# A change to a kernel

A Trainium2 kernel in raw Bass. Each change is traced through the code before it is run; then its result is given, and at the end why.

## The inputs

From the reference program:

~~~python
kernel_name = 'mk_prb_d1_jaxref_r8_66ae17'
_drawn_inputs = setup_inputs
def setup_inputs(seed: int=0):
    np.random.seed(seed)
    _w = jnp.asarray
    def _L0_attn_setup():
        import jax, jax.numpy as jnp
        import numpy as np
        HIDDEN = 256
        HEADS = 16
        HEAD_DIM = HIDDEN // HEADS
        NEG = -10000000000.0
        key = jax.random.key(seed)
        k1, k2, k3 = jax.random.split(key, 3)
        x = jax.random.normal(k1, (2, 256, HIDDEN), dtype=jnp.float32)
        w_qkv = jax.random.normal(k2, (HIDDEN, 3 * HIDDEN), dtype=jnp.float32) / np.sqrt(HIDDEN)
        w_out = jax.random.normal(k3, (HIDDEN, HIDDEN), dtype=jnp.float32) / np.sqrt(HIDDEN)
        return {'x': x, 'w_qkv': w_qkv, 'w_out': w_out}
    _L0_attn_in = _L0_attn_setup()
    def _L0_ffn_setup():
        import jax, jax.numpy as jnp
        import numpy as np
        BF16 = jnp.bfloat16
        E4M3 = jnp.float8_e4m3fn
        FEATURES = 256
        HIDDEN = 1024
        B, S = (4, 256)
        def _qdot(x, w, out_dtype=BF16):
            return jnp.dot(x.astype(E4M3), w.astype(E4M3), preferred_element_type=out_dtype)
        key = jax.random.key(seed)
        k1, k2, k3 = jax.random.split(key, 3)
        x = jax.random.normal(k1, (B, S, FEATURES), dtype=BF16)
        w_gating = jax.random.normal(k2, (2, FEATURES, HIDDEN), dtype=jnp.float32) / np.sqrt(FEATURES)
        w_linear = jax.random.normal(k3, (HIDDEN, FEATURES), dtype=jnp.float32) / np.sqrt(HIDDEN)
        return {'x': x, 'w_gating': w_gating, 'w_linear': w_linear}
    _L0_ffn_in = _L0_ffn_setup()
    _d = {'L0_attn_x': _L0_attn_in['x'], 'L0_attn_w_qkv': _L0_attn_in['w_qkv'], 'L0_attn_w_out': _L0_attn_in['w_out'], 'L0_ffn_w_gating': _L0_ffn_in['w_gating'], 'L0_ffn_w_linear': _L0_ffn_in['w_linear']}
    _x0 = _d['L0_attn_x']
    _d['L0_attn_x'] = jax.random.normal(jax.random.fold_in(jax.random.key(seed), 1), (16, 256, 256), dtype=_x0.dtype)
    del _x0
    return _d
def setup_inputs(seed=0):
    import zlib
    import numpy as np
    out = dict(_drawn_inputs(seed))
    spreads = {}
    factors = {}
    for name, (base, spread) in spreads.items():
        noise = np.random.default_rng([zlib.crc32(name.encode()), seed]).standard_normal(out[name].shape)
        drawn = base * np.exp(spread * noise) if base else spread * noise
        out[name] = jnp.asarray(drawn.astype(out[name].dtype))
    for name, factor in factors.items():
        out[name] = (out[name] * factor).astype(out[name].dtype)
    return out
~~~

## The kernel

This version passes the check below. Parts that the changes do not touch are left out, as marked.

~~~python
from contextlib import ExitStack
import concourse.bass as bass
from concourse import mybir
F32 = mybir.dt.float32
F32R = mybir.dt.float32r
BF16 = mybir.dt.bfloat16
FP8 = mybir.dt.float8e4
ALU = mybir.AluOpType
ACT = mybir.ActivationFunctionType
AXIS_X = mybir.AxisListType.X
P = 128
EPS = 1e-5
MASKED = -1e30
def attention_ffn(nc, x, w_qkv, w_out, w_gating, w_linear, out):
    B, S, D = x.shape
    H = 16
    DH = D // H
    HID = w_linear.shape[0]
    KD = D // P
    TILES = B * S // P
    CT = 4
    C = CT * P
    CHUNKS = TILES // CT
    J = HID // P
    QT = S // P
    HG = 4
    PAIRS = H // 2
    UNITS = 6
    NB = 4
    ROW = P // 2 - 1
    WARM_UP = 30
    Q_SCALE = DH ** -0.5
    QLO, QHI, KHI, KLO = range(4)
    x_tiles = x.rearrange("b (t p) d -> p (b t) d", p=P)
    out_tiles = out.rearrange("b (t p) d -> b p t d", p=P)
    xt_store = nc.dram_tensor("xt_store", (B, P, 2 * KD, S), F32, kind="Internal").ap()
    ctx = ExitStack()
    with ctx:
        def sb(name, shape, dt):
            return ctx.enter_context(nc.sbuf_tensor(name, shape, dt))
        def sem(name):
            return ctx.enter_context(nc.semaphore(name))
# ... lines 43 to 49 left out
        wg8 = sb("wg8", [P, 2, KD, HID], FP8)
        wl8 = sb("wl8", [P, J, D], FP8)
        xn = sb("xn", [P, CT, D], F32)
        xt_part = sb("xt_part", [P, 2, KD, C], F32R)
        def xt_home(c):
            return stack[NB - 1][:, 0:PAIRS // 2, :, :].rearrange("p (a k h) z s -> p a k (h z s)", a=2, k=KD) if c == 1 else xt_part
# ... lines 56 to 59 left out
        act8 = [sb("act8", [P, J, C], FP8), act_spare]
# ... lines 61 to 66 left out
        ident = sb("ident", [P, P], F32)
        zeros = sb("zeros", [2 * DH, S], F32)
        causal = sb("causal", [P, QT, P], BF16)
        masked = sb("masked", [P, 3, 512], BF16)
        xs = [sb(f"xs{i}", [P, 2, KD, S], F32R) for i in range(2)]
        qk_part = sb("qk_part", [P, 2, 4, S], F32R)
        v_aug = [sb(f"v_aug{i}", [P, QT, H, 2 * DH], F32) for i in range(3)]
        row_max = sb("row_max", [P, 2, QT, H], F32)
        neg_max = [sb(f"neg_max{i}", [PAIRS, S], F32R) for i in range(2)]
        qk_raw = w_raw[:, 1, :].rearrange("p (g a s) -> p g a s", g=2, a=2)
        y = [w_raw[:, 0, i * QT * D:(i + 1) * QT * D].rearrange("p (t d) -> p t d", t=QT) for i in range(2)]
        r_den = sb("r_den", [P, 2, 2, S // 32], F32)
        o_by_q = wg8[:, :, :, :].rearrange("p g k n -> p (g k n)").bitcast(F32).rearrange("p (u c n) -> p u c n", u=2, c=2)
        ot_raw = xn[:, 2:4, :]
        o_norm = xn[:, 0:2, :]
        ot_part = xt_part[:, :, :, 0:S]
        ps = ctx.enter_context(nc.psum_tensor("ps", [P, 8, 512], F32))
        max_ps, exp_ps, pv_ps, misc = ps[:, 0:3, :], ps[:, 3:5, :], ps[:, 5, :], ps[:, 6:8, :]
        gate_ps, up_ps = [max_ps[:, 0, :], max_ps[:, 1, :]], [max_ps[:, 2, :], pv_ps]
        down_ps = [exp_ps[:, 0, :], exp_ps[:, 1, :]]
        def xt_ps(c, k):
            return exp_ps[:, k, :] if c == 0 else misc[:, k, :]
        x0_in = [sem(f"x0_in{i}") for i in range(2)]
        x_in = [sem(f"x_in{i}") for i in range(CHUNKS - 1)]
        wg_in = [sem(f"wg_in{i}") for i in range(2)]
        wl_in, wq_in = sem("wl_in"), sem("wq_in")
        wg_cast = [sem(f"wg_cast{i}") for i in range(2)]
        wl_cast, wq_scaled, wq_hi_done, wq_split = sem("wl_cast"), sem("wq_scaled"), sem("wq_hi_done"), sem("wq_split")
# ... lines 95 to 109 left out
        neg_done = [sem(f"neg_done{i}") for i in range(2)]
# ... lines 111 to 113 left out
        pv_ready, o_by_q_done = sem("pv_ready"), sem("o_by_q_done")
        den_done, o_norm_done = sem("den_done"), sem("o_norm_done")
        ot_ready, ot_hi, ot_lo, ot_used = sem("ot_ready"), sem("ot_hi"), sem("ot_lo"), sem("ot_used")
        y_done = sem("y_done")
        y_stored = [sem(f"y_stored{i}") for i in range(2)]
        ot_lo_last, out_ready, y_last = sem("ot_lo_last"), sem("out_ready"), sem("y_last")
        def exp_banks(b, n):
            return max_ps[:, 0:2, :] if b == B - 1 and n in (2, 4) else exp_ps
        def pv_bank(b, c):
            return max_ps[:, 2, :] if b == B - 1 and c == 0 else pv_ps
        def maxt_bank(b, c):
            return misc[:, 1, :] if b == B - 1 else misc[:, 1 - c, :]
        def y_bank(b, t):
            return exp_ps[:, t, 0:D] if b == B - 1 else misc[:, 0, t * D:(t + 1) * D]
        def by_batch(b):
            return b < B - 2
        block = ctx.enter_context(nc.Block())
        def at(c, n):
            return isinstance(c, int) and c == n
        def by_head(w, which):
            return w.rearrange("p (g j u d) -> p g u d j", g=2, u=2, d=DH) if which < 2 else w
        def by_row(w, which):
            return w.rearrange("p (g u d j) -> p g u d j", g=2, u=2, d=DH) if which < 2 else w
        def settled(eng):
            eng.nop(nofuse=True)
        def has(b):
            return 0 <= b < B
        @block.sync
        def _(sp):
            def load_x(c, n, done):
                sp.dma_start(xres[:, c * CT:(c + n) * CT, :], x_tiles[:, c * CT:(c + n) * CT, :]).then_inc(done, 16)
            for i in range(2):
                half = slice(i * CT // 2, (i + 1) * CT // 2)
                sp.dma_start(xres[:, half, :], x_tiles[:, half, :]).then_inc(x0_in[i], 16)
            def load_wg(i):
                half = slice(i * HID // 2, (i + 1) * HID // 2)
                sp.dma_start(wg_raw[:, :, :, half].rearrange("p g k n -> p (g k) n"),
                             w_gating.rearrange("g (k p) n -> p (g k) n", p=P)[:, :, half]).then_inc(wg_in[i], 16)
            load_wg(0)
            load_x(1, 1, x_in[0])
# ... lines 154 to 157 left out
            def store_xt(c):
                sp.wait_ge(xt_lo, KD * (c + 1))
                for i in range(C // S):
                    sp.dma_start(xt_store[bass.ds(c * (C // S) + i, 1)].rearrange("b p k s -> (b p) k s"),
                                 xt_home(c)[:, :, :, i * S:(i + 1) * S].rearrange("p a k s -> p (a k) s").bitcast(F32)
                                 ).then_inc(xt_stored, 16)
# ... lines 164 to 167 left out
            for c in range(1, CHUNKS - 3):
# ... lines 169 to 175 left out
                sp.dma_start(stack[c - 1][3:P:4, :, :, :].rearrange("p j a s -> p (j a) s").bitcast(F32),
                             zeros[:, :].unsqueeze(1).broadcast_to([2 * DH, 2 * PAIRS, S])).then_inc(stack_zero, 16)
            sp.wait_ge(stack_zero, 16 * NB)
            for i in range(NB):
# ... lines 180 to 182 left out
            def load_xs(b):
                if b >= 2:
                    sp.wait_ge(v_ready, b - 1)
                if b == 2:
                    sp.wait_ge(xt_stored, 16 * B)
                sp.dma_start(xs[b % 2][:, :, :, :].rearrange("p a k s -> p (a k) s").bitcast(F32),
                             xt_store[b]).then_inc(xs_in[b % 2], 16)
            def fill_stack(b, g):
                sp.wait_ge(qk_lo[g], b + 1)
                if b >= NB:
                    sp.wait_ge(exp_ready, UNITS * (b - NB) + 3 * (g + 1))
                half = slice(4 * g, 4 * g + 4)
                for slot, parts in enumerate((slice(QHI, KLO), slice(QHI, KLO + 1, 2), slice(QLO, KLO, 2))):
                    sp.dma_start(stack[b % NB][slot:P:4, half, :, :].bitcast(F32),
                                 qk_part[:, g, parts, :].bitcast(F32)).then_inc(stacked[g], 16)
            def place_max(b, c):
                sp.wait_ge(neg_done[c], b + 1)
                sp.dma_start(stack[b % NB][ROW:P:64, 4 * c:4 * c + 4, 0, :].bitcast(F32),
                             neg_max[c][:, :].bitcast(F32)).then_inc(neg_in[c], 16)
            def store_y(b):
                if b == B - 1:
                    for t in range(QT):
                        sp.wait_ge(y_last, t + 1)
                        sp.dma_start(out_tiles[b][:, t, :], y[b % 2][:, t, :]).then_inc(y_stored[b % 2], 16)
                else:
                    sp.wait_ge(y_done, b + 1)
                    sp.dma_start(out_tiles[b], y[b % 2][:, :, :]).then_inc(y_stored[b % 2], 16)
# ... lines 210 to 238 left out
        def _(pool):
            chain = [0]
            def link(ins):
                chain[0] += 1
                ins.then_inc(const_step, 1)
                pool.wait_ge(const_step, chain[0])
# ... lines 245 to 251 left out
            def find_rstd(c):
                pool.wait_ge(stats_done, c + 1)
                settled(pool)
                nc.gpsimd.tensor_scalar(var_eps[:], mean_var[:, :, 1], EPS, None, ALU.add).then_inc(eps_added, 1)
                pool.wait_ge(eps_added, c + 1)
                nc.gpsimd.tensor_tensor(rstd[:], var_eps[:], minus_half[:], ALU.pow).then_inc(rstd_done, 1)
            nc.gpsimd.memset(zeros[:, :], 0.0).then_inc(v_ones, 1)
            nc.gpsimd.memset(v_aug[2][:, :, :, :], 1.0).then_inc(v_ones, 1)
            find_rstd(0)
            find_rstd(1)
            def add_ffn(c, i):
                pool.wait_ge(ffn_done, 2 * c + i + 1)
                t = c * CT + 2 * i
                nc.gpsimd.tensor_tensor(xres[:, t:t + 2, :], xres[:, t:t + 2, :], ffn[:, i], ALU.add).then_inc(residual_done, 1)
            def split_qk(b, g):
                pool.wait_ge(qk_hi[g], b + 1)
                nc.gpsimd.tensor_tensor(qk_part[:, g, QLO:KLO + 1:3, :], qk_raw[:, g, :, :], qk_part[:, g, QHI:KLO, :].bitcast(F32),
                                        ALU.subtract).then_inc(qk_lo[g], 1)
            for c in range(CHUNKS):
                if 1 <= c < CHUNKS - 1:
                    pool.wait_ge(xn_done, c + 2)
                if c == 1:
                    pool.wait_ge(wq_in, 32)
                    nc.gpsimd.tensor_scalar(w_raw[:, :, 0:D], w_raw[:, :, 0:D], Q_SCALE, None, ALU.mult).then_inc(wq_scaled, 1)
                if c >= 2:
                    add_ffn(c - 2, 1)
# ... lines 278 to 287 left out
            add_ffn(CHUNKS - 1, 0)
            add_ffn(CHUNKS - 1, 1)
            def mask(b, n):
                pool.wait_ge(exp_done, UNITS * b + n + 1)
                width = P if n % 3 == 0 else 2 * P
                diag = arena[:, n, :, :].rearrange("p e (h q) -> p (e h) q", q=width)[:, :, 0:P]
                nc.gpsimd.affine_select(diag, diag, pattern=[[0, 1024 // width], [1, P]], compare_op=ALU.is_ge, fill=0.0,
                                        base=0, channel_multiplier=-1).then_inc(p_masked[n // 3], 1)
            def split_ot(b, c):
                n = 2 if by_batch(b) else 1
                half = slice(c, c + n)
                pool.wait_ge(ot_hi, 2 * b + c + n)
                nc.gpsimd.tensor_tensor(ot_part[:, 1, half, :], ot_raw[:, half, :], ot_part[:, 0, half, :].bitcast(F32),
                                        ALU.subtract).then_inc(ot_lo, n)
            for s in range(B):
                if has(s - 2):
                    mask(s - 2, 5)
                if has(s - 3):
                    split_ot(s - 3, 0)
                if s >= 1 and has(s + 1):
                    split_qk(s + 1, 0)
                if has(s - 1):
                    mask(s - 1, 1)
                    mask(s - 1, 2)
                if s >= 1 and has(s + 1):
                    split_qk(s + 1, 1)
                if has(s - 1):
                    mask(s - 1, 3)
                    mask(s - 1, 4)
                if s < B - 1:
                    mask(s, 0)
            mask(B - 2, 5)
            split_ot(B - 3, 0)
            for n in range(3):
                mask(B - 1, n)
            split_ot(B - 2, 0)
            for n in range(3, UNITS):
                mask(B - 1, n)
            split_ot(B - 2, 1)
            split_ot(B - 1, 0)
        @block.vector
        def _(dve):
            def tile(c, i):
                return xres[:, bass.ds(c * CT + i, 1), :].rearrange("p a d -> p (a d)")
            def find_stats(c, i):
                if at(c, 0) and i % 2 == 0:
                    dve.wait_ge(x0_in[i // 2], 16)
                elif i == 0:
                    dve.wait_ge(x_in[c - 1], 16)
                ins = nc.vector.bn_stats(stats[:, i, :], tile(c, i))
                if i == CT - 1:
                    ins.then_inc(stats_step, 1)
            def aggregate(c):
                dve.wait_ge(stats_step, c + 1)
                settled(dve)
                for i in range(CT):
                    last = nc.vector.bn_aggr(mean_var[:, i, :], stats[:, i, :])
                last.then_inc(stats_done, 1)
            def normalize(c, i):
                if i == 0:
                    dve.wait_ge(rstd_done, c + 1)
                    if not at(c, 0):
                        dve.wait_ge(xt_ready, KD * c)
                ins = nc.vector.tensor_scalar(xn[:, i, :], tile(c, i), mean_var[:, i, 0:1], rstd[:, i:i + 1],
                                              ALU.subtract, ALU.mult)
                if i == CT - 1:
                    ins.then_inc(xn_done, 1)
            def split_xt(c, k):
                dve.wait_ge(xt_hi, KD * c + k + 1)
                nc.vector.tensor_tensor(xt_home(c)[:, 1, k, :], xt_ps(c, k), xt_home(c)[:, 0, k, :].bitcast(F32),
                                        ALU.subtract).then_inc(xt_lo, 1)
            for i in range(2):
                nc.vector.memset(v_aug[i][:, :, :, :], 1.0).then_inc(v_ones, 1)
            for i in range(CT):
                find_stats(0, i)
            aggregate(0)
            for i in range(CT):
                normalize(0, i)
            dve.wait_ge(wg_in[0], 16)
            for i in range(2):
                cols = slice(i * HID // 4, (i + 1) * HID // 4)
                nc.vector.tensor_copy(wg8[:, :, :, cols], wg_raw[:, :, :, cols], saturate=False).then_inc(wg_cast[0], 1)
            for i in range(CT):
                find_stats(1, i)
            def split_wq(i, k):
                cols = slice(i * D, (i + 1) * D)
                dve.wait_ge(wq_hi_done, KD * i + k + 1)
                nc.vector.tensor_tensor(by_row(wq_part[:, 1, k, cols], i), by_head(w_raw[:, k, cols], i),
                                        by_row(wq_part[:, 0, k, cols].bitcast(F32), i), ALU.subtract).then_inc(wq_split, 1)
            def activate(c, j):
                dve.wait_ge(gelu_done, J * c + j + 1)
                dve.wait_ge(up_ready, J * c + j + 1)
                if c >= 2 and j == 0:
                    dve.wait_ge(down_ready, 2 * (c - 1))
                nc.vector.tensor_tensor(act8[c % 2][:, j, :], up_ps[j % 2], gate[:, j % 2, :], ALU.mult, saturate=False).then_inc(act_done, 1)
            for c in range(CHUNKS):
                for j in range(J):
                    activate(c, j)
                    if c == 0:
                        if j == 0:
                            aggregate(1)
                        if j == 1:
                            half = slice(HID // 2, HID)
                            dve.wait_ge(wg_in[1], 16)
                            nc.vector.tensor_copy(wg8[:, 1, :, half], wg_raw[:, 1, :, half], saturate=False).then_inc(wg_cast[1], 1)
                        if j in (2, 3):
                            normalize(1, 2 * j - 4)
# ... lines 395 to 429 left out
                    if c < CHUNKS - 1 and j in (6, 7):
                        split_xt(c + 1, j - 6)
            def find_max(b, n):
                dve.wait_ge(max_ready, UNITS * b + n + 1)
                if n == 0 and b >= 2:
                    dve.wait_ge(maxt_ready[1], b - 1)
                heads, qt = (4, 0) if n % 3 == 0 else (2, 1)
                width = 512 // heads
                j0 = n // 3 * 4 + (n % 3 - 1) * 2 if qt else n // 3 * 4
                for u in range(2):
                    place = (2 * (UNITS * b + n) + u) % 3
                    for i in range(heads):
                        col = PAIRS * (n // 3) + 4 * u + j0 % 4 + i
                        last = nc.vector.tensor_tensor_reduce(
                            masked[:, place, i * width:(i + 1) * width], max_ps[:, place, i * width:(i + 1) * width],
                            causal[:, 1 - qt:2, :].rearrange("p a k -> p (a k)"), 1.0, -3e38,
                            ALU.add, ALU.max, row_max[:, b % 2, qt, col:col + 1])
                    last.then_inc(max_done, 1)
            def o_to_rows(b, c):
                dve.wait_ge(pv_ready, 2 * b + c + 1)
                if b >= 1:
                    dve.wait_ge(o_norm_done, 2 * b if by_batch(b - 1) else 2 * b - 1 + c)
                nc.vector.transpose(o_by_q[:, :, c, :], pv_bank(b, c).rearrange("p (u n) -> p u n", u=2)).then_inc(o_by_q_done, 1)
            def normalize_o(b, c):
                n = 2 if by_batch(b) else 1
                half = slice(c, c + n)
                done = 2 * b + c + n
                o = o_by_q[:, :, half, :].rearrange("p u c (k e) -> p u (c k) e", e=2 * DH)
                den = r_den[:, :, half, :].rearrange("p u c k -> p u (c k)")
                dve.wait_ge(o_by_q_done, done)
                nc.vector.reciprocal(den, o[:, :, :, DH]).then_inc(den_done, n)
                dve.wait_ge(den_done, done)
                nc.vector.tensor_tensor(o_norm[:, half, :].rearrange("p c (k u d) -> p u (c k) d", u=2, d=DH), o[:, :, :, 0:DH],
                                        den.unsqueeze(3).broadcast_to([P, 2, n * S // 32, DH]), ALU.mult).then_inc(o_norm_done, n)
                dve.wait_ge(o_norm_done, done)
                if b >= 1:
                    dve.wait_ge(ot_lo, done - 2)
                nc.vector.transpose(ot_raw[:, half, :].rearrange("p c s -> p (c s)"),
                                    o_norm[:, half, :].rearrange("p c s -> p (c s)")).then_inc(ot_ready, n)
            def add_x(b):
                dve.wait_ge(ot_used, 2 * b + 2)
                if b >= 2:
                    dve.wait_ge(y_stored[b % 2], 16 * (b // 2))
                nc.vector.tensor_tensor(y[b % 2][:, :, :], misc[:, 0, :].rearrange("p (t d) -> p t d", t=QT),
                                        xres[:, b * QT:(b + 1) * QT, :], ALU.add).then_inc(y_done, 1)
            for s in range(B):
                if has(s - 1):
                    find_max(s - 1, 5)
                if has(s - 2):
                    o_to_rows(s - 2, 0)
                if has(s):
                    find_max(s, 0)
                    find_max(s, 1)
                if has(s):
                    find_max(s, 2)
                if has(s - 2):
                    o_to_rows(s - 2, 1)
                if has(s):
                    find_max(s, 3)
                    find_max(s, 4)
                if has(s - 2):
                    normalize_o(s - 2, 0)
                if has(s - 3):
                    add_x(s - 3)
            find_max(B - 1, 5)
            o_to_rows(B - 2, 0)
            normalize_o(B - 2, 0)
            add_x(B - 3)
            o_to_rows(B - 2, 1)
            normalize_o(B - 2, 1)
            for c in range(2):
                o_to_rows(B - 1, c)
                normalize_o(B - 1, c)
            add_x(B - 2)
            dve.wait_ge(ot_hi, 2 * B)
            nc.vector.tensor_tensor(ot_part[:, 1, 1, :], ot_raw[:, 1, :], ot_part[:, 0, 1, :].bitcast(F32), ALU.subtract).then_inc(ot_lo_last, 1)
            dve.wait_ge(y_stored[1], 16 * (B // 2 - 1))
            for t in range(QT):
                dve.wait_ge(out_ready, t + 1)
                nc.vector.tensor_tensor(y[1][:, t, :], y_bank(B - 1, t), xres[:, (B - 1) * QT + t, :], ALU.add).then_inc(y_last, 1)
        @block.scalar
        def _(act):
            def cast_xt(c, k):
                act.wait_ge(xt_ready, KD * c + k + 1)
                nc.scalar.copy(x8[c % 2][:, k, :], xt_ps(c, k), saturate=False).then_inc(x8_done, 1)
            def round_xt(c, k):
                if c >= 2 and k == 0:
                    act.wait_ge(xt_stored, 16 * (C // S) * c)
                nc.scalar.copy(xt_home(c)[:, 0, k, :], xt_ps(c, k)).then_inc(xt_hi, 1)
            def gelu(c, j):
                act.wait_ge(gate_ready, J * c + j + 1)
                if c >= 1 or j >= 2:
                    act.wait_ge(act_done, J * c + j - 1)
                nc.scalar.activation(gate[:, j % 2, :], gate_ps[j % 2], ACT.Gelu_apprx_tanh).then_inc(gelu_done, 1)
            def copy_ffn(c, i):
                act.wait_ge(down_ready, 2 * c + i + 1)
                if c >= 1:
                    act.wait_ge(residual_done, 2 * c + i - 1)
                nc.scalar.copy(ffn[:, i], down_ps[i].rearrange("p (t d) -> p t d", t=2)).then_inc(ffn_done, 1)
            def round_wq(i, k):
                if i == k == 0:
                    act.wait_ge(wq_scaled, 1)
                cols = slice(i * D, (i + 1) * D)
                nc.scalar.copy(by_row(wq_part[:, 0, k, cols], i), by_head(w_raw[:, k, cols], i)).then_inc(wq_hi_done, 1)
            def copy_qk(b, g):
                act.wait_ge(qk_ready[g], b + 1)
                if b >= 1:
                    act.wait_ge(qk_lo[g], b)
                nc.scalar.copy(qk_raw[:, g, :, :], misc[:, 1, :].rearrange("p (a s) -> p a s", a=2)).then_inc(qk_copied[g], 1)
            def round_qk(b, g):
                act.wait_ge(qk_copied[g], b + 1)
                if b >= 1:
                    act.wait_ge(stacked[g], 48 * b)
                nc.scalar.copy(qk_part[:, g, QHI:KLO, :], qk_raw[:, g, :, :]).then_inc(qk_hi[g], 1)
            def evacuate_v(b):
                act.wait_ge(v_ready, b + 1)
                if b < 3:
                    act.wait_ge(v_ones, 3)
                else:
                    act.wait_ge(pv_ready, 2 * (b - 2))
                nc.scalar.copy(v_aug[b % 3][:, :, :, 0:DH], misc[:, 0, :].rearrange("p (t h d) -> p t h d", t=QT, h=H)).then_inc(v_done, 1)
            def negate_max(b, c):
                act.wait_ge(maxt_ready[c], b + 1)
                if b >= 1:
                    act.wait_ge(neg_in[c], 16 * b)
                nc.scalar.mul(neg_max[c][:, :], maxt_bank(b, c)[0:PAIRS, 0:S], -1.0).then_inc(neg_done[c], 1)
            def exponent(b, n):
                act.wait_ge(exp_ready, UNITS * b + n + 1)
                if b >= 1 and n % 3 == 0:
                    act.wait_ge(pv_ready, 2 * (b - 1) + n // 3 + 1)
                nc.scalar.activation(arena[:, n, :, :], exp_banks(b, n), ACT.Exp).then_inc(exp_done, 1)
            def round_ot(b, c):
                n = 2 if by_batch(b) else 1
                half = slice(c, c + n)
                act.wait_ge(ot_ready, 2 * b + c + n)
                if b == 0:
                    act.wait_ge(xt_stored, 16 * B)
                else:
                    act.wait_ge(ot_used, 2 * b + c + n - 2)
                nc.scalar.copy(ot_part[:, 0, half, :], ot_raw[:, half, :]).then_inc(ot_hi, n)
            act.wait_ge(consts, 1)
            nc.scalar.activation(gate[:, 0, 0:CT], ident[:, 0:CT], ACT.Gelu_apprx_tanh)
            for k in range(KD):
                cast_xt(0, k)
            for c in range(CHUNKS):
                for j in range(J):
                    gelu(c, j)
                    if c == 0 and j in (0, 3):
                        round_xt(0, j // 3)
                    if c == 0 and j in (1, 2):
                        half = slice(HID // 2, HID)
                        act.wait_ge(wg_in[1], 16)
                        nc.scalar.copy(wg8[:, 0, j - 1, half], wg_raw[:, 0, j - 1, half], saturate=False).then_inc(wg_cast[1], 1)
                    if c == 0 and j in (5, 6):
                        cast_xt(1, j - 5)
                    for i in {(0, 3): (0,), (0, 4): (1,), (0, 7): (2, 3)}.get((c, j), ()):
                        rows = slice(2 * i, 2 * i + 2)
                        act.wait_ge(wl_in, 16)
                        nc.scalar.copy(wl8[:, rows, :], wl_raw[:, rows, :], saturate=False).then_inc(wl_cast, 1)
                    if c == 1 and j in (0, 1):
                        round_xt(1, j)
# ... lines 591 to 649 left out
                if has(s - 1):
                    exponent(s - 1, 4)
                if has(s + 1):
                    round_qk(s + 1, 1)
                if has(s - 1):
                    exponent(s - 1, 5)
                if has(s + 2):
                    copy_qk(s + 2, 0)
                if s < B - 1:
                    exponent(s, 0)
                if has(s + 2):
                    round_qk(s + 2, 0)
            round_ot(B - 3, 0)
            exponent(B - 1, 0)
            negate_max(B - 1, 1)
            exponent(B - 1, 1)
            exponent(B - 1, 2)
            round_ot(B - 2, 0)
            for n in range(3, UNITS):
                exponent(B - 1, n)
            round_ot(B - 2, 1)
            for c in range(2):
                round_ot(B - 1, c)
        @block.tensor
        def _(pe):
            def transpose_x(c, k):
                if k == 0:
                    pe.wait_ge(xn_done, c + 1)
                if c >= 2:
                    pe.wait_ge(xt_lo, KD * (c - 1) + k + 1)
                for i in range(CT):
                    last = nc.tensor.transpose(xt_ps(c, k)[:, i * P:(i + 1) * P], xn[:, i, k * P:(k + 1) * P], ident[:])
                last.then_inc(xt_ready, 1)
            def keep_warm(n, bank):
                for i in range(n):
                    nc.tensor.transpose(bank[:, 0:P], ident[:], ident[:])
            def gate_and_up(c, j):
# ... lines 687 to 694 left out
                for k in range(KD):
                    last = nc.tensor.matmul(gate_ps[j % 2], wg8[:, 0, k, j * P:(j + 1) * P], x8[c % 2][:, k, :],
                                            start=(k == 0), stop=(k == KD - 1))
                last.then_inc(gate_ready, 1)
                if c >= 1 or j >= 2:
                    pe.wait_ge(act_done, J * c + j - 1)
                for k in range(KD):
                    last = nc.tensor.matmul(up_ps[j % 2], wg8[:, 1, k, j * P:(j + 1) * P], x8[c % 2][:, k, :],
                                            start=(k == 0), stop=(k == KD - 1))
                last.then_inc(up_ready, 1)
            def down(c, piece):
                i, t, second = piece // 4, piece // 2 % 2, piece % 2
# ... lines 707 to 717 left out
                if piece % 4 == 3:
                    last.then_inc(down_ready, 1)
            TERMS = [(a, z, kt) for a, z in ((0, 0), (0, 1), (1, 0)) for kt in range(KD)]
            def project_qk(b, u):
                if u == 0:
                    pe.wait_ge(xs_in[b % 2], 16 * (b // 2 + 1))
                for s in range(2):
                    col = s * D + u * P
                    for i, (a, z, kt) in enumerate(TERMS):
                        last = nc.tensor.matmul(misc[:, 1, s * S:(s + 1) * S], wq_part[:, a, kt, col:col + P],
                                                xs[b % 2][:, z, kt, :], start=(i == 0), stop=(i == len(TERMS) - 1))
                last.then_inc(qk_ready[u], 1)
            def project_v(b):
                for t in range(QT):
                    for i, (a, z, kt) in enumerate(TERMS):
                        last = nc.tensor.matmul(misc[:, 0, t * D:(t + 1) * D], xs[b % 2][:, z, kt, t * P:(t + 1) * P],
                                                wq_part[:, a, kt, 2 * D:3 * D], start=(i == 0), stop=(i == len(TERMS) - 1))
                last.then_inc(v_ready, 1)
# ... lines 736 to 769 left out
            def max_scores(b, n):
                unit = UNITS * b + n
                st = stack[b % NB]
                if n % 3 == 0:
                    pe.wait_ge(stacked[n // 3], 48 * (b + 1))
                if 2 * unit - 1 >= 1:
                    pe.wait_ge(max_done, 2 * unit - 1)
                heads, qt = (4, 0) if n % 3 == 0 else (2, 1)
                width = 512 // heads
                j0 = n // 3 * 4 + (n % 3 - 1) * 2 if qt else n // 3 * 4
                for i in range(heads):
                    for u in range(2):
                        rows = slice(64 * u, 64 * u + ROW)
                        last = nc.tensor.matmul(max_ps[:, (2 * unit + u) % 3, i * width:(i + 1) * width],
                                                st[rows, j0 + i, 0, qt * P:(qt + 1) * P], st[rows, j0 + i, 1, 0:width],
                                                start=True, stop=True)
                last.then_inc(max_ready, 1)
            def exp_scores(b, n):
                unit = UNITS * b + n
                st = stack[b % NB]
                if n % 3 == 0:
                    pe.wait_ge(neg_in[n // 3], 16 * (b + 1))
                if unit == 0:
                    pe.wait_ge(ffn_done, 2 * CHUNKS)
                if b == B - 1 and n in (2, 4):
                    pe.wait_ge(max_done, 2 * UNITS * B)
                    if n == 4:
                        pe.wait_ge(exp_done, unit - 1)
                elif b == B - 1 and n in (3, 5):
                    pe.wait_ge(exp_done, unit - 1)
                elif unit >= 1:
                    pe.wait_ge(exp_done, unit)
                heads, kt = (4, 1) if n % 3 == 0 else (2, 0)
                width = 512 // heads
                j0 = n // 3 * 4 if kt else n // 3 * 4 + (n % 3 - 1) * 2
                for i in range(heads):
                    for u in range(2):
                        rows = slice(64 * u, 64 * u + ROW + 1)
                        last = nc.tensor.matmul(exp_banks(b, n)[:, u, i * width:(i + 1) * width],
                                                st[rows, j0 + i, 1, kt * P:(kt + 1) * P], st[rows, j0 + i, 0, kt * P:S],
                                                start=True, stop=True)
                last.then_inc(exp_ready, 1)
            def times_v(b, c):
                va = v_aug[b % 3]
                pe.wait_ge(p_masked[c], 3 * (b + 1))
                if c == 0:
                    pe.wait_ge(v_done, b + 1)
                if b == B - 1:
                    pe.wait_ge(*((max_done, 2 * UNITS * B) if c == 0 else (o_by_q_done, 2 * b)))
                elif 2 * b + c >= 1:
                    pe.wait_ge(o_by_q_done, 2 * b + c)
                for u in range(2):
                    for kt in range(QT):
                        for i in range(HG):
                            if kt == 0:
                                cols = arena[:, 3 * c + 1 + i // 2, u, i % 2 * S:(i % 2 + 1) * S]
                            else:
                                cols = arena[:, 3 * c, u, i * P:(i + 1) * P]
                            last = nc.tensor.matmul(pv_bank(b, c)[32 * i:32 * i + 32, u * S + kt * P:(u + 1) * S],
                                                    va[:, kt, 2 * (HG * c + i) + u, :], cols,
                                                    start=(kt == 0), stop=(kt == QT - 1), tile_position=(0, 32 * i),
                                                    skip_group_check=True)
                last.then_inc(pv_ready, 1)
            def transpose_max(b, c):
                pe.wait_ge(max_done, 2 * UNITS * b + UNITS * (c + 1))
                for t in range(QT):
                    last = nc.tensor.transpose(maxt_bank(b, c)[0:PAIRS, t * P:(t + 1) * P],
                                               row_max[:, b % 2, t, PAIRS * c:PAIRS * (c + 1)], ident[:])
                last.then_inc(maxt_ready[c], 1)
            def project_out(b, c):
                if 2 * b + c < 2 * B - 1:
                    pe.wait_ge(ot_lo, 2 * b + c + 1)
                else:
                    pe.wait_ge(ot_lo_last, 1)
                for t in range(QT):
                    first = c == 0 and (t == 0 or b == B - 1)
                    for i, (a, z) in enumerate(((0, 0), (0, 1), (1, 0))):
                        last = nc.tensor.matmul(y_bank(b, t), ot_part[:, z, c, t * P:(t + 1) * P],
                                                wq_part[:, a, c, 3 * D:4 * D], start=(first and i == 0), stop=(c == 1 and i == 2),
                                                skip_group_check=True)
                    if b == B - 1 and c == 1:
                        last.then_inc(out_ready, 1)
                if not (b == B - 1 and c == 1):
                    last.then_inc(ot_used, 1)
            pe.wait_ge(gelu_done, J * CHUNKS)
            for n in range(4):
                max_scores(0, n)
                down(CHUNKS - 1, 2 * n)
                down(CHUNKS - 1, 2 * n + 1)
            pe.wait_ge(qk_copied[1], 2)
# ... lines 860 to 864 left out
            exp_scores(0, 0)
            pe.wait_ge(neg_done[0], 1)
            project_qk(2, 0)
            max_scores(1, 0)
# ... lines 869 to 875 left out
            exp_scores(0, 2)
            pe.wait_ge(neg_done[1], 1)
            project_v(2)
            max_scores(1, 3)
# ... lines 880 to 883 left out
            exp_scores(0, 4)
            pe.wait_ge(neg_done[0], 2)
            project_qk(3, 0)
            max_scores(1, 5)
            exp_scores(0, 5)
            times_v(0, 0)
            for s in range(2, B):
# ... lines 891 to 894 left out
                if has(s - 1):
                    pe.wait_ge(*((y_done, s - 3) if s >= 4 else (v_done, s + 1)))
                    transpose_max(s - 1, 1)
                if has(s + 1):
# ... lines 899 to 904 left out
                if has(s + 1):
                    pe.wait_ge(neg_done[1], s)
                    project_v(s + 1)
                if has(s - 1):
# ... lines 909 to 914 left out
                    exp_scores(s - 1, 3)
                if has(s):
                    max_scores(s, 3)
                    pe.wait_ge(qk_copied[1], min(s + 2, B))
                    transpose_max(s, 0)
                if has(s - 3):
                    pe.wait_ge(*((v_done, s + 2) if has(s + 1) else (neg_done[1], s) if has(s - 1) else (y_done, s - 3)))
                    project_out(s - 3, 0)
                if has(s - 1):
                    exp_scores(s - 1, 4)
                if has(s):
                    max_scores(s, 4)
                if has(s - 3):
                    project_out(s - 3, 1)
                if has(s + 2):
                    pe.wait_ge(neg_done[0], s + 1)
                    project_qk(s + 2, 0)
                if has(s - 1):
                    exp_scores(s - 1, 5)
                if has(s):
                    max_scores(s, 5)
                if has(s - 1):
                    times_v(s - 1, 0)
            exp_scores(B - 1, 0)
            pe.wait_ge(y_done, B - 3)
            project_out(B - 3, 0)
            pe.wait_ge(neg_done[0], B)
            transpose_max(B - 1, 1)
            project_out(B - 3, 1)
            exp_scores(B - 1, 1)
            exp_scores(B - 1, 2)
            times_v(B - 2, 1)
            for n in range(3, UNITS):
                exp_scores(B - 1, n)
            times_v(B - 1, 0)
            pe.wait_ge(y_done, B - 2)
            project_out(B - 2, 0)
            keep_warm(4, misc[:, 1, :])
            times_v(B - 1, 1)
            project_out(B - 2, 1)
            pe.wait_ge(exp_done, UNITS * B)
            project_out(B - 1, 0)
            keep_warm(12, misc[:, 1, :])
            project_out(B - 1, 1)
_INS = ["L0_attn_x", "L0_attn_w_qkv", "L0_attn_w_out", "L0_ffn_w_gating", "L0_ffn_w_linear"]
_OUTS = [((16, 256, 256), "float32")]
def kernel(**inputs):
    import numpy as _np
    import concourse.bacc as _bacc
    from concourse import mybir as _mybir
    from concourse.bass_utils import run_bass_kernel_spmd as _run
    nc = _bacc.Bacc("TRN2", target_bir_lowering=False, num_devices=1)
    arrays, args = {}, []
    for name in _INS:
        a = _np.ascontiguousarray(inputs[name])
        arrays[f"in_{name}_dram"] = a
        args.append(nc.dram_tensor(f"in_{name}_dram", a.shape, _mybir.dt.from_np(a.dtype), kind="ExternalInput").ap())
    for i, (shape, dtype) in enumerate(_OUTS):
        dt = _mybir.dt.from_np(_np.dtype(dtype))
        args.append(nc.dram_tensor(f"out_{i}_dram", shape, dt, kind="ExternalOutput").ap())
# ... lines 975 to 979 left out
~~~

## The check

Each version is built for the chip and then run in the instruction-level simulator with its race detector on. The run must end, and the outputs must be finite and agree with the reference within bounds. A version can fail by a data race, a semaphore race, a deadlock, NaN or inf, wrong values, a read of memory that it has not written, or a refusal by the build. The simulator fills memory that was never written with NaN and refuses most reads of bytes that still belong to an earlier tile.

## Change 1, to the kernel above

~~~diff
--- before.py
+++ after.py
@@ -79,7 +79,7 @@
         o_by_q = wg8[:, :, :, :].rearrange("p g k n -> p (g k n)").bitcast(F32).rearrange("p (u c n) -> p u c n", u=2, c=2)
         ot_raw = xn[:, 2:4, :]
         o_norm = xn[:, 0:2, :]
-        ot_part = xt_part[:, :, :, 0:S]
+        ot_part = [xt_part[:, :, :, i * S:(i + 1) * S] for i in range(2)]
         ps = ctx.enter_context(nc.psum_tensor("ps", [P, 8, 512], F32))
         max_ps, exp_ps, pv_ps, misc = ps[:, 0:3, :], ps[:, 3:5, :], ps[:, 5, :], ps[:, 6:8, :]
         gate_ps, up_ps = [max_ps[:, 0, :], max_ps[:, 1, :]], [max_ps[:, 2, :], pv_ps]
@@ -124,9 +124,9 @@
         def maxt_bank(b, c):
             return misc[:, 1, :] if b == B - 1 else misc[:, 1 - c, :]
         def y_bank(b, t):
-            return exp_ps[:, t, 0:D] if b == B - 1 else misc[:, 0, t * D:(t + 1) * D]
+            return exp_ps[:, t, 0:D] if b == B - 1 else misc[:, int(b == B - 2), t * D:(t + 1) * D]
         def by_batch(b):
-            return b < B - 2
+            return b < B - 1
         block = ctx.enter_context(nc.Block())
         def at(c, n):
             return isinstance(c, int) and c == n
@@ -297,7 +297,7 @@
                 n = 2 if by_batch(b) else 1
                 half = slice(c, c + n)
                 pool.wait_ge(ot_hi, 2 * b + c + n)
-                nc.gpsimd.tensor_tensor(ot_part[:, 1, half, :], ot_raw[:, half, :], ot_part[:, 0, half, :].bitcast(F32),
+                nc.gpsimd.tensor_tensor(ot_part[b % 2][:, 1, half, :], ot_raw[:, half, :], ot_part[b % 2][:, 0, half, :].bitcast(F32),
                                         ALU.subtract).then_inc(ot_lo, n)
             for s in range(B):
                 if has(s - 2):
@@ -317,13 +317,12 @@
                 if s < B - 1:
                     mask(s, 0)
             mask(B - 2, 5)
-            split_ot(B - 3, 0)
             for n in range(3):
                 mask(B - 1, n)
-            split_ot(B - 2, 0)
+            split_ot(B - 3, 0)
             for n in range(3, UNITS):
                 mask(B - 1, n)
-            split_ot(B - 2, 1)
+            split_ot(B - 2, 0)
             split_ot(B - 1, 0)
         @block.vector
         def _(dve):
@@ -470,7 +469,7 @@
                 dve.wait_ge(ot_used, 2 * b + 2)
                 if b >= 2:
                     dve.wait_ge(y_stored[b % 2], 16 * (b // 2))
-                nc.vector.tensor_tensor(y[b % 2][:, :, :], misc[:, 0, :].rearrange("p (t d) -> p t d", t=QT),
+                nc.vector.tensor_tensor(y[b % 2][:, :, :], misc[:, int(b == B - 2), :].rearrange("p (t d) -> p t d", t=QT),
                                         xres[:, b * QT:(b + 1) * QT, :], ALU.add).then_inc(y_done, 1)
             for s in range(B):
                 if has(s - 1):
@@ -487,22 +486,23 @@
                 if has(s):
                     find_max(s, 3)
                     find_max(s, 4)
+                if s == B - 1:
+                    find_max(s, 5)
+                    o_to_rows(s - 1, 0)
                 if has(s - 2):
                     normalize_o(s - 2, 0)
-                if has(s - 3):
+                if has(s - 3) and s < B - 1:
                     add_x(s - 3)
-            find_max(B - 1, 5)
-            o_to_rows(B - 2, 0)
+            o_to_rows(B - 2, 1)
+            add_x(B - 4)
             normalize_o(B - 2, 0)
-            add_x(B - 3)
-            o_to_rows(B - 2, 1)
-            normalize_o(B - 2, 1)
             for c in range(2):
                 o_to_rows(B - 1, c)
                 normalize_o(B - 1, c)
+            add_x(B - 3)
+            dve.wait_ge(ot_hi, 2 * B)
+            nc.vector.tensor_tensor(ot_part[1][:, 1, 1, :], ot_raw[:, 1, :], ot_part[1][:, 0, 1, :].bitcast(F32), ALU.subtract).then_inc(ot_lo_last, 1)
             add_x(B - 2)
-            dve.wait_ge(ot_hi, 2 * B)
-            nc.vector.tensor_tensor(ot_part[:, 1, 1, :], ot_raw[:, 1, :], ot_part[:, 0, 1, :].bitcast(F32), ALU.subtract).then_inc(ot_lo_last, 1)
             dve.wait_ge(y_stored[1], 16 * (B // 2 - 1))
             for t in range(QT):
                 dve.wait_ge(out_ready, t + 1)
@@ -562,11 +562,11 @@
                 n = 2 if by_batch(b) else 1
                 half = slice(c, c + n)
                 act.wait_ge(ot_ready, 2 * b + c + n)
-                if b == 0:
+                if b < 2:
                     act.wait_ge(xt_stored, 16 * B)
                 else:
-                    act.wait_ge(ot_used, 2 * b + c + n - 2)
-                nc.scalar.copy(ot_part[:, 0, half, :], ot_raw[:, half, :]).then_inc(ot_hi, n)
+                    act.wait_ge(ot_used, 2 * b + c + n - 4)
+                nc.scalar.copy(ot_part[b % 2][:, 0, half, :], ot_raw[:, half, :]).then_inc(ot_hi, n)
             act.wait_ge(consts, 1)
             nc.scalar.activation(gate[:, 0, 0:CT], ident[:, 0:CT], ACT.Gelu_apprx_tanh)
             for k in range(KD):
@@ -659,15 +659,14 @@
                     exponent(s, 0)
                 if has(s + 2):
                     round_qk(s + 2, 0)
-            round_ot(B - 3, 0)
             exponent(B - 1, 0)
             negate_max(B - 1, 1)
             exponent(B - 1, 1)
             exponent(B - 1, 2)
-            round_ot(B - 2, 0)
+            round_ot(B - 3, 0)
             for n in range(3, UNITS):
                 exponent(B - 1, n)
-            round_ot(B - 2, 1)
+            round_ot(B - 2, 0)
             for c in range(2):
                 round_ot(B - 1, c)
         @block.tensor
@@ -844,7 +843,7 @@
                 for t in range(QT):
                     first = c == 0 and (t == 0 or b == B - 1)
                     for i, (a, z) in enumerate(((0, 0), (0, 1), (1, 0))):
-                        last = nc.tensor.matmul(y_bank(b, t), ot_part[:, z, c, t * P:(t + 1) * P],
+                        last = nc.tensor.matmul(y_bank(b, t), ot_part[b % 2][:, z, c, t * P:(t + 1) * P],
                                                 wq_part[:, a, c, 3 * D:4 * D], start=(first and i == 0), stop=(c == 1 and i == 2),
                                                 skip_group_check=True)
                     if b == B - 1 and c == 1:
@@ -924,7 +923,7 @@
                     exp_scores(s - 1, 4)
                 if has(s):
                     max_scores(s, 4)
-                if has(s - 3):
+                if has(s - 3) and s < B - 1:
                     project_out(s - 3, 1)
                 if has(s + 2):
                     pe.wait_ge(neg_done[0], s + 1)
@@ -936,25 +935,25 @@
                 if has(s - 1):
                     times_v(s - 1, 0)
             exp_scores(B - 1, 0)
-            pe.wait_ge(y_done, B - 3)
-            project_out(B - 3, 0)
             pe.wait_ge(neg_done[0], B)
             transpose_max(B - 1, 1)
-            project_out(B - 3, 1)
             exp_scores(B - 1, 1)
             exp_scores(B - 1, 2)
             times_v(B - 2, 1)
+            project_out(B - 4, 1)
             for n in range(3, UNITS):
                 exp_scores(B - 1, n)
             times_v(B - 1, 0)
-            pe.wait_ge(y_done, B - 2)
-            project_out(B - 2, 0)
-            keep_warm(4, misc[:, 1, :])
+            pe.wait_ge(y_done, B - 3)
+            project_out(B - 3, 0)
             times_v(B - 1, 1)
-            project_out(B - 2, 1)
+            project_out(B - 3, 1)
+            pe.wait_ge(neg_done[1], B)
+            for c in range(2):
+                project_out(B - 2, c)
             pe.wait_ge(exp_done, UNITS * B)
             project_out(B - 1, 0)
-            keep_warm(12, misc[:, 1, :])
+            keep_warm(8, max_ps[:, 0, :])
             project_out(B - 1, 1)
 _INS = ["L0_attn_x", "L0_attn_w_qkv", "L0_attn_w_out", "L0_ffn_w_gating", "L0_ffn_w_linear"]
 _OUTS = [((16, 256, 256), "float32")]
~~~

### Trace

1. The hunks in order (B = 16, CHUNKS = 8, C = 512, S = 256, KD = 2).
 - `ot_part` becomes two views of `xt_part`, columns 0..255 and 256..511.
 - `y_bank`: batch 14 moves from bank `misc[:, 0]` to `misc[:, 1]`. `by_batch`: batch 14 turns from two halves to one whole.
 - Pool: `split_ot` indexes `ot_part[b % 2]`; `split_ot(13,0)` and `split_ot(14,0)` move later, `split_ot(14,1)` goes. Semaphores `ot_hi`, `ot_lo`.
 - Vector: `add_x(14)` reads misc bank 1. Trip s = 15 gains `find_max(15,5)` and `o_to_rows(14,0)` before `normalize_o(13,0)`, and loses `add_x(12)`; the tail is reordered. Semaphores `o_norm_done`, `o_by_q_done`, `pv_ready`, `y_done`.
 - Scalar: `round_ot` waits `xt_stored` for b < 2, else `ot_used` two batches back; tail calls move.
 - Tensor: `project_out` uses `ot_part[b % 2]`; calls for batches 12 to 14 move; two waits go with them and `neg_done[1]` arrives; `keep_warm(4, ...)` goes and the other goes to 8 in `max_ps[:, 0]`.

2. Is the second view legal and free? `xt_part` is `[P, 2, KD, C]` with C = 512, so `i * S:(i + 1) * S` for i = 1 is 256..512, inside the tensor. No bytes are added. The `xt_store` DMAs read these columns; there are CHUNKS * C // S = 16 of them, each adding 16, so `xt_stored` ends at 256. `if b < 2: act.wait_ge(xt_stored, 16 * B)` waits for 256. Batch 1 therefore writes the upper half only after every store has landed. Whether an omitted line uses the upper half is not visible.

3. Reuse of the two halves. `project_out` adds 1 to `ot_used` per (b, c), except (15, 1).
 - b = 2: `2 * b + c + n - 4` = 4 + 0 + 2 - 4 = 2, which is both halves of batch 0, the earlier user of view 0.
 - b = 8: 16 + 2 - 4 = 14, batches 0 to 6 complete.
 - b = 15, n = 1: c = 0 gives 27, c = 1 gives 28, that is (13, 0) and (13, 1), the earlier users of view 1.
 The counts name the right readers.

4. Does single-buffered `ot_raw` still hold? Batch 14 has `done` = 30 and waits `ot_lo` >= 28, which `split_ot(13,0)` supplies. Batch 15 waits 29 and 30; `split_ot(14,0)` adds 2 and takes it from 28 to 30 in one go. `split_ot(15,0)` waits `ot_hi` 31, and Vector's own split waits 32. The arithmetic agrees with n = 2 for batch 14.

5. Vector, ordinary trip, for the reuse of `o_by_q`. `o_to_rows(b, c)` contains `dve.wait_ge(o_norm_done, 2 * b if by_batch(b - 1) else 2 * b - 1 + c)`. `normalize_o(b, c)` ends its product with `.then_inc(o_norm_done, n)`, and each whole batch adds 2.
 - s = 2: `o_to_rows(0,0)` has no such wait; `o_to_rows(0,1)`; `normalize_o(0,0)` brings `o_norm_done` to 2.
 - s = 3: `o_to_rows(1,0)` waits 2, met in the trip before.
 - s = 8: `o_to_rows(6,0)` waits 12; `normalize_o(5,0)` at s = 7 made it 12. Met.
 - s = 14: `o_to_rows(12,0)` waits 24, met; `normalize_o(12,0)` makes it 26.
 In each of these trips the normalization of the previous batch stands earlier in Vector's stream.

6. Vector, last trip, s = 15, in order: `find_max(14,5)`; `o_to_rows(13,0)` waits 26, met; `find_max(15,0)` to `(15,2)`; `o_to_rows(13,1)` waits 26, met; `find_max(15,3)`, `(15,4)`; then the new `find_max(s, 5)` and `o_to_rows(s - 1, 0)`, which is `o_to_rows(14, 0)`; only then `normalize_o(s - 2, 0)`, which is `normalize_o(13, 0)`.
 Question: what does `o_to_rows(14,0)` need? `pv_ready` >= 29, then `by_batch(13)` is 13 < 15, true, so `o_norm_done` >= 28. Its value is 26. The step from 26 to 28 comes from `normalize_o(13,0)`, the next call on the same engine.
 Vector stops at the wait and never issues the instruction that would meet it.

7. Could anything else raise `o_norm_done`? Among the printed lines it is incremented only in `normalize_o`, and `normalize_o` is called only by Vector: once per trip at s - 2, and in the tail for 14 and 15. The omitted Vector lines stand in the FFN loop, before any attention batch. `wait_ge` blocks the engine's own stream, and the Trainium skill describes the Vector queue as strict FIFO, so the later increment cannot overtake. Did the old condition behave otherwise? `by_batch(13)` was 13 < 14, also true, with the same value 28; but there `o_to_rows(B - 2, 0)` stood after the loop, behind `normalize_o(13,0)`.

8. Does everything before this point get there? `find_max(15,5)` needs `max_scores(15,5)`, which needs `max_done` 2 * 101 - 1 = 201 out of unit 101. `find_max(15,4)`, unit 100, brings `max_done` to 202. Met. In PE's trip 15, `project_out(12,1)` is skipped and `project_out(12,0)` remains; its wait there is the `neg_done[1]` branch with 15, since `has(16)` is false and `has(14)` true; the increment comes from batch 14's negation. `times_v(14,0)` at the trip's end waits `o_by_q_done` 28, given by `o_to_rows(13,1)`. So `pv_ready` can reach 29, and the stop is at `o_norm_done`.

9. What follows the stop. PE's `times_v(14,1)` waits `o_by_q_done` 29, which needs `o_to_rows(14,0)`; PE stops there. `project_out(12,1)` stands behind it and is never issued. Scalar's `round_ot(13,0)` waits `ot_ready` 28 from `normalize_o(13,0)` and stops. SP then lacks the last `y_done` values. No engine can release Vector.

10. The remaining places, briefly. The move of batch 14 into misc bank 1 is ordered by `pe.wait_ge(neg_done[1], B)`, after Scalar has read the transposed maxima there. `keep_warm(8, max_ps[:, 0, :])` follows `pe.wait_ge(exp_done, UNITS * B)`, so the exponent of that bank is over. All of it lies past the stop.

11. Weighing. The view bounds, the `ot_used` counts and the `ot_lo` counts close. The self-wait in trip s = 15 is certain on every schedule: `o_to_rows(14,0)` waits for 28 on `o_norm_done` while the only source of that value is queued behind it on Vector. No earlier fault appeared in the printed lines. The forecast is a deadlock near the end of the attention part.

Verdict before the run: it deadlocks (chance of passing: 2 in 100).

### Result

The version deadlocked.

~~~text
DeadlockException: Deadlock detected!
simulate(): machine quiescent with 41 timeline(s) still parked — deadlock:
  Core 0: DVE waits for an instruction of its own.
  Core 0: DVE is stuck at I-1990 (StreamTranspose, kernel.py:451): o_norm_done (Sem170) is 26 and must be >= 28. 
~~~

## Trying a fix

Step 6 found this fault: DVE's stuck StreamTranspose is the one in `o_to_rows(14, 0)`, and the message's 26 and 28 for `o_norm_done` are that step's numbers. `normalize_o(13, 0)` must stand ahead of it; `find_max(s, 5)` can keep its new place.

~~~diff
--- before.py
+++ after.py
@@ -489,7 +489,8 @@
                 if s == B - 1:
                     find_max(s, 5)
-                    o_to_rows(s - 1, 0)
                 if has(s - 2):
                     normalize_o(s - 2, 0)
+                if s == B - 1:
+                    o_to_rows(s - 1, 0)
                 if has(s - 3) and s < B - 1:
                     add_x(s - 3)
~~~

`normalize_o(13, 0)` needs `o_by_q_done` 28 and `ot_lo` 26, neither of which rests on `o_to_rows(14, 0)`, so 28 on `o_norm_done` is reached. Then `times_v(14, 1)` gets 29 and `project_out(12, 1)` follows. The tail's counts for `ot_used`, `ot_lo` and `y_done` close as printed. The remaining risk is a second fault past the stop, such as the order of SP's left-out stores and placements or a use of bank `misc[:, 1]`. Chance of passing: 87 in 100.

The patched version passed the check.

The run confirms that the order `normalize_o(13, 0)`, then `o_to_rows(14, 0)` ends the deadlock, and no second fault showed in the check; the patched version was not run on a chip. The patch cures the fault. It gives up one part of the change: batch 14's first transpose, and so `times_v(14, 1)`, again waits behind batch 13's normalization. The other hunks passed together, none alone. The remark on SP's left-out stores was a guess. That `ot_lo` reaches 26 also rests on left-out Scalar lines, where `round_ot(12, 0)` must stand; the run bears it out.

## Why change 1 failed

The order of the calls in the code decides: an engine blocked in a wait cannot issue the increment that stands behind it in its own stream. The wait guards `o_by_q`, a single buffer that is still to be read for batch 13 when batch 14 would overwrite it. Before the change, program order put that read ahead of the wait, so the wait could be met; lowering the wait's count instead would have lost unread rows.

A chip would likely hang too (not run): the Trainium skill calls VectorE's queue strict FIFO, so nothing behind the wait could satisfy it.

The trace in hindsight. The forecast was right, and step 6 decided it. Step 8 is false in "`max_done` 2 * 101 - 1 = 201 out of unit 101" and "unit 100, brings `max_done` to 202": `UNITS * b + n` is 95 for (15, 5), so the wait is 189, and `find_max(15,4)`, unit 94, brings 190. It is still met. Step 2's "The `xt_store` DMAs read these columns; there are" 16 is too wide: `xt_home(1)` lies in `stack`, so 14 of the 16 read `xt_part`, 7 of them its upper half; the 256 stands. Step 1 is false in "two waits go with them": the wait for `y_done` at B - 3 moves with `project_out(13, 0)`, and only the one at B - 2 is dropped. Step 7 rested on left-out Vector lines, and the result settles that nothing there raised `o_norm_done` to 28. Step 2 left open whether a left-out line uses the upper half; the patched version keeps both `ot_part` views and passed, so nothing there conflicts in the check.

To carry over. When calls are reordered on one engine's queue, compute each wait at its new place and check that no increment it needs depends, directly or through another engine, on a call now behind it on the same engine.
